# A change to a kernel

A Trainium2 kernel in Tile for eight cores. Each change is traced through the code before it is run; then its result is given, and at the end why.

## The inputs

From the reference program:

~~~python
kernel_name = 'mk_macaron_d1_jaxref_r8_3621d6'
_drawn_inputs = setup_float32
def setup_float32(seed: int=0):
    np.random.seed(seed)
    _w = jnp.asarray
    def _L0_attn_setup():
        import jax, jax.numpy as jnp
        import numpy as np
        B, N, DE, H, DH = (2, 128, 128, 16, 64)
        DK = H * DH
        MIN_EXP = -30.0
        EPS = 0.0001
        key = jax.random.key(0)
        ks = jax.random.split(key, 8)
        def g(i, shape, sc=1.0):
            return jax.random.normal(ks[i], shape, jnp.float32) * sc
        freqs = 10000.0 ** (-np.arange(DH // 2, dtype=np.float64) / (DH // 2))
        omega = jnp.asarray(np.tile(freqs[None, :], (H, 1)), jnp.float32)
        return {'x': g(0, (B, N, DE)), 'Wq': g(1, (DE, 2 * DK), 1.0 / np.sqrt(DE)), 'Wk': g(2, (DE, 2 * DK), 1.0 / np.sqrt(DE)), 'Wv': g(3, (DE, 2 * DK), 1.0 / np.sqrt(DE)), 'Wo': g(4, (2 * DK, DE), 1.0 / np.sqrt(2 * DK)), 'omega': omega, 'mu_raw': g(5, (H,)) - 2.0, 'sigma_raw': g(6, (H,)), 'eta_raw': jnp.ones((H,), jnp.float32), 'gamma_raw': jnp.ones((H,), jnp.float32), 'tau': jnp.ones((H,), jnp.float32), 'nu_raw': jnp.ones((H,), jnp.float32) * 4.0}
    _L0_attn_in = _L0_attn_setup()
    def _L0_ffn_setup():
        import jax, jax.numpy as jnp
        import numpy as np
        B, S, D = (4, 256, 128)
        E, K = (8, 2)
        H = 176
        key = jax.random.key(0)
        kx, kr, k1, k2, k3 = jax.random.split(key, 5)
        s = 0.02
        return {'x': jax.random.normal(kx, (B, S, D), dtype=jnp.float32), 'w_router': jax.random.normal(kr, (E, D), dtype=jnp.float32) * s, 'w1': jax.random.normal(k1, (E, D, H), dtype=jnp.float32) * s, 'w2': jax.random.normal(k2, (E, H, D), dtype=jnp.float32) * s, 'w3': jax.random.normal(k3, (E, D, H), dtype=jnp.float32) * s}
    _L0_ffn_in = _L0_ffn_setup()
    _d = {'L0_attn_x': _L0_attn_in['x'], 'L0_attn_Wq': _L0_attn_in['Wq'], 'L0_attn_Wk': _L0_attn_in['Wk'], 'L0_attn_Wv': _L0_attn_in['Wv'], 'L0_attn_Wo': _L0_attn_in['Wo'], 'L0_attn_omega': _L0_attn_in['omega'], 'L0_attn_mu_raw': _L0_attn_in['mu_raw'], 'L0_attn_sigma_raw': _L0_attn_in['sigma_raw'], 'L0_attn_eta_raw': _L0_attn_in['eta_raw'], 'L0_attn_gamma_raw': _L0_attn_in['gamma_raw'], 'L0_attn_tau': _L0_attn_in['tau'], 'L0_attn_nu_raw': _L0_attn_in['nu_raw'], 'L0_ffn_w_router': _L0_ffn_in['w_router'], 'L0_ffn_w1': _L0_ffn_in['w1'], 'L0_ffn_w2': _L0_ffn_in['w2'], 'L0_ffn_w3': _L0_ffn_in['w3']}
    _x0 = _d['L0_attn_x']
    _d['L0_attn_x'] = jax.random.normal(jax.random.fold_in(jax.random.key(0), 1), (8, 512, 128), dtype=_x0.dtype)
    del _x0
    return _d
def setup_float32(seed=0):
    import zlib
    import numpy as np
    out = dict(_drawn_inputs(seed))
    spreads = {'L0_attn_eta_raw': (1.0, 0.6),
     'L0_attn_gamma_raw': (1.0, 0.6),
     'L0_attn_tau': (1.0, 0.2),
     'L0_attn_nu_raw': (4.0, 0.6)}
    factors = {'L0_ffn_w_router': 8.0, 'L0_ffn_w1': 8.0, 'L0_ffn_w2': 8.0, 'L0_ffn_w3': 8.0}
    for name, (base, spread) in spreads.items():
        noise = np.random.default_rng([zlib.crc32(name.encode()), seed]).standard_normal(out[name].shape)
        drawn = base * np.exp(spread * noise) if base else spread * noise
        out[name] = jnp.asarray(drawn.astype(out[name].dtype))
    for name, factor in factors.items():
        out[name] = (out[name] * factor).astype(out[name].dtype)
    return out
def setup_inputs():
    return {k: jnp.asarray(v).astype(jnp.bfloat16) for k, v in setup_float32(0).items()}
~~~

## The kernel

This version passes the check below. Parts that the changes do not touch are left out, as marked.

~~~python
import math
import concourse.bass as bass
import concourse.tile as tile
from concourse import mybir
A = mybir.ActivationFunctionType
O = mybir.AluOpType
F32, BF, F32R, I32 = mybir.dt.float32, mybir.dt.bfloat16, mybir.dt.float32r, mybir.dt.int32
GROUPS = [list(range(8))]
C8 = ("core_a", "core_b", "hbm")
NG = 4
MAGIC = 12582912.0
TWO_PI = 2.0 * math.pi
PI_HI = 6.28125
PI_LO = TWO_PI - PI_HI
def input_shard_spec():
    spec = {"L0_attn_x": (None, C8, None), "L0_attn_omega": (C8, None)}
    for n in ("mu_raw", "sigma_raw", "eta_raw", "gamma_raw", "tau", "nu_raw"):
        spec["L0_attn_" + n] = (C8,)
    return spec
def kernel(tc, ins, outs):
    nc = tc.nc
    V, S, P, T = nc.vector, nc.scalar, nc.gpsimd, nc.tensor
# ... lines 23 to 25 left out
    EN = mybir.EngineType
    ACT, PE_, DVE_, POOL_ = EN.Activation, EN.PE, EN.DVE, EN.Pool
    with ExitStack() as es:
        es.enter_context(tc.manual_schedule(engines={ACT, PE_, DVE_, POOL_}))
        cst = es.enter_context(tc.tile_pool(name="cst", bufs=1))
        wk = es.enter_context(tc.tile_pool(name="wk", bufs=2))
        wk1 = es.enter_context(tc.tile_pool(name="wk1", bufs=1))
        wk3 = es.enter_context(tc.tile_pool(name="wk3", bufs=3))
        px = es.enter_context(tc.tile_pool(name="px", bufs=3, space=bass.MemoryType.PSUM))
        pt = es.enter_context(tc.tile_pool(name="pt", bufs=2, space=bass.MemoryType.PSUM))
        pm = es.enter_context(tc.tile_pool(name="pm", bufs=2, space=bass.MemoryType.PSUM))
        py = es.enter_context(tc.tile_pool(name="py", bufs=1, space=bass.MemoryType.PSUM))
        def mmt(shape, dtype=F32):
            return pm.tile(shape, dtype, name="mm", tag="mm")
        xb = cst.tile([128, NG, 128], BF, name="xb")
        w1 = cst.tile([128, 8, 176], BF, name="w1")
        w3 = cst.tile([128, 8, 176], BF, name="w3")
        w2 = cst.tile([128, 11, 128], BF, name="w2")
        prm = cst.tile([128, 6, 2], BF, name="prm")
        omrow = cst.tile([1, 2, 2, 32], BF, name="omrow")
        wr_b = cst.tile([8, 128], BF, name="wr_b")
        wq = cst.tile([128, 2, 128], BF, name="wq")
        wkk = cst.tile([128, 2, 128], BF, name="wkk")
        wv = cst.tile([128, 2, 128], BF, name="wv")
        wo = cst.tile([128, 2, 128], BF, name="wo")
# ... lines 51 to 53 left out
        def load_param(eng, k):
            eng.dma_start(out=prm[:, k, :], in_=ins["L0_attn_" + names[k]][:].unsqueeze(0).to_broadcast([128, 2]))
# ... lines 56 to 66 left out
        identf = cst.tile([128, 128], F32, name="identf")
        identb = cst.tile([128, 128], BF, name="identb")
# ... lines 69 to 71 left out
        P.affine_select(out=identf[:], in_=identf[:], pattern=[[-1, 128]], compare_op=O.not_equal, fill=1.0, base=0, channel_multiplier=1)
        for k in range(2, 5):
            load_param(nc.gpsimd, k)
        iot = wk.tile([128, 512], I32, name="iot", tag="L")
        sgn = cst.tile([128, 1], F32, name="sgn")
# ... lines 77 to 79 left out
        io = wk.tile([128, 2, 512], I32, name="io", tag="L")
        sel = cst.tile([128, 2, 2], BF, name="sel")
# ... lines 82 to 85 left out
        mhalf = cst.tile([128, 1], F32, name="mhalf")
        V.memset(mhalf[:], -0.5)
        halfpi = cst.tile([128, 1], F32, name="halfpi")
        V.memset(halfpi[:], math.pi / 2)
        onesb = cst.tile([128, 128], BF, name="onesb")
        V.memset(onesb[:], 1.0)
        cen = cst.tile([128, 128], BF, name="cen")
        V.tensor_copy(identb[:], identf[:])
        V.tensor_scalar(cen[:], identf[:], -1.0 / 128.0, None, O.add)
        AX = mybir.AxisListType.X
        def exp_tanh(ex, df):
            S.activation(ex, df, A.Tanh, scale=0.5)
        def exp_of_tanh(ex, tmp):
            V.tensor_scalar(tmp, ex, -1.0, 1.0, O.mult, O.add)
            V.reciprocal(tmp, tmp)
            V.scalar_tensor_tensor(out=ex, in0=ex, scalar=1.0, in1=tmp, op0=O.add, op1=O.mult)
        TSETS = ((0, 2), (2, 5), (5, 8), (8, 11))
        def ffn_experts(n, xTb, gt, wa, wb, finish, po, scl, on_act, idle=None):
            hg = wk.tile([128, 4, 1408], BF, name="f_hg", tag="DG")
            late1, late2 = [], []
            def tr(k, c):
                lo, hi = TSETS[c]
                ph = mmt([128, hi - lo, 128], BF)
                for j in range(lo, hi):
                    T.transpose(ph[:, j - lo, :], hg[:, k, 128 * j : 128 * j + 128], identb[:])
                hT = wk3.tile([128, 3, 128], BF, name="f_hT", bufs=5)
                if on_act(k, c):
                    S.copy(hT[:, 0 : hi - lo, :], ph[:])
                else:
                    V.tensor_copy(hT[:, 0 : hi - lo, :], ph[:])
                late2.append((k, c, hT))
            def w2mm(k, c, hT):
                lo, hi = TSETS[c]
                for j in range(lo, hi):
                    T.matmul(po[0][:, k, :], hT[:, j - lo, :], w2[:, j, :], start=(k == 0 and j == 0), stop=(k == n - 1 and j == 10), skip_group_check=True)
                if c == 3:
                    finish(k, po[0][:, k, :])
            def pgate(c, k):
                if idle and (c, k) == (2, 0):
                    idle()
                pg = pt.tile([128, 352], F32, name="pg", tag="pp")
                T.matmul(pg[:], xTb[:, k, :], wa[:, 2 * c : 2 * c + 2, :].rearrange("p e h -> p (e h)"))
                sg = wk3.tile([128, 352], F32, name="f_sg")
                S.activation(sg[:], pg[:], A.Silu, scale=scl[:, k : k + 1])
                return sg
            items = [(c, k) for k in range(n) for c in range(4)]
            nxt = pgate(*items[0])
            for i, (c, k) in enumerate(items):
                if True:
# ... lines 135 to 137 left out
                    pu = px.tile([128, 352], F32, name="pu", tag="xp")
# ... lines 139 to 164 left out
            yield
        def run(gen):
            for _ in gen:
                pass
        def exchange(dst, src, **pat):
            with tc.collective(replica_groups=GROUPS, shared_outs=[dst], sems=1) as cc:
                inc = cc.remote_dma_broadcast_einops(dst, src, remote_sem=cc.sems[0], **pat)
                cc.wait_inc(cc.sems[0], inc, acquire=[dst])
        dtf = cst.tile([128, 2, 512], F32, name="dtf")
        xTb1 = cst.tile([128, NG, 128], F32R, name="xTb1")
        gt1 = cst.tile([128, NG, 8], F32, name="gt1")
        x1 = cst.tile([128, NG, 128], F32, name="x1")
        wr_ = wk.tile([128, 2, 8, 176], F32R, name="w13r", tag="DG")
        CS = cst.tile([128, 2, 512], BF, name="CS")
        ang = wk1.tile([128, 512], F32, name="ang", tag="M1")
        rn = wk1.tile([128, 512], F32, name="rn", tag="M2")
        mv1 = cst.tile([128, 4, 2], F32, name="mv1")
        rs1 = cst.tile([128, 4], F32, name="rs1")
        st = wk.tile([128, 4, 6], F32, name="ln_st")
# ... lines 184 to 186 left out
        xTr = wk1.tile([128, NG, 128], BF, name="xTr", tag="SQ")
# ... lines 188 to 192 left out
        wrT_b = cst.tile([128, 8], BF, name="wrT_b")
        V.tensor_copy(wrT_b[:], ps[:])
        wrT = cst.tile([128, 8], F32, name="wrT")
        V.tensor_copy(wrT[:], ps[:])
        cenf = cst.tile([128, 128], F32, name="cenf")
        for g in range(NG):
            V.bn_aggr(out=mv1[:, g, :], in_=st[:, g, :])
        V.tensor_scalar(rs1[:], mv1[:, :, 1], 1e-5, None, O.add)
        P.tensor_tensor(out=rs1[:], in0=rs1[:], in1=mhalf[:].to_broadcast([128, 4]), op=O.pow)
        P.iota(iot[:], pattern=[[1, 512]], base=0, channel_multiplier=0)
        pc = px.tile([128, 512], F32, name="pc", tag="xp")
        T.matmul(pc[:], cen[:], xTr[:].rearrange("p g t -> p (g t)"))
        pl = pt.tile([128, NG + 1, 8], F32, name="pl", tag="pp")
        T.matmul(pl[:, NG, :], onesb[:], wrT_b[:])
        for g in range(NG):
            T.matmul(pl[:, g, :], xTr[:, g, :], wrT_b[:])
        warm = px.tile([128, 512], F32, name="warm", tag="xp")
        for _ in range(2):
            T.matmul(warm[:], identb[:], xTr[:].rearrange("p g t -> p (g t)"))
        em = cst.tile([128, 2], F32, name="em")
        ab = cst.tile([128, 4, 2], F32, name="ab")
        S.copy(xTb1[:].rearrange("p g t -> p (g t)"), pc[:])
        for c in range(4):
            P.tensor_copy(wr_[:, 1, 2 * c : 2 * c + 2], w3[:, 2 * c : 2 * c + 2])
        S.activation(em[:], prm[:, 0, :], A.Tanh, scale=0.5)
        S.copy(wr_[:, 0, 0:2], w1[:, 0:2])
        lg = wk.tile([128, 4, 8], F32, name="f_lg")
        top = wk.tile([128, 4, 8], F32, name="f_top")
        ex = wk.tile([128, 4, 8], F32, name="f_ex")
        df = wk.tile([128, 4, 8], F32, name="f_df")
        sm8 = wk.tile([128, 4, 8], F32, name="f_sm8")
        sm1 = wk.tile([128, 4], F32, name="f_sm")
        B8 = [128, 4, 8]
        V.tensor_tensor(out=lg[:], in0=mv1[:, :, 0:1].to_broadcast(B8), in1=pl[:, NG : NG + 1, :].to_broadcast(B8), op=O.mult)
        V.tensor_tensor(out=lg[:], in0=pl[:, 0:NG, :], in1=lg[:], op=O.subtract)
        for g in range(NG):
            V.max(top[:, g, :], lg[:, g, :])
        V.tensor_tensor(out=df[:], in0=lg[:], in1=top[:, :, 0:1].to_broadcast(B8), op=O.subtract)
        V.tensor_tensor(out=df[:], in0=df[:], in1=rs1[:].unsqueeze(2).to_broadcast(B8), op=O.mult)
        exp_tanh(ex[:], df[:])
        V.tensor_copy(wr_[:, 0, 2:4], w1[:, 2:4])
        V.tensor_tensor(out=gt1[:], in0=lg[:], in1=top[:, :, 1:2].to_broadcast(B8), op=O.is_ge)
        exp_of_tanh(ex[:], sm8[:])
        V.reduce_sum(out=sm1[:], in_=ex[:], axis=AX)
        V.tensor_tensor(out=gt1[:], in0=gt1[:], in1=ex[:], op=O.mult)
        V.reciprocal(sm1[:], sm1[:])
        V.scalar_tensor_tensor(out=sm1[:], in0=sm1[:], scalar=0.5, in1=rs1[:], op0=O.mult, op1=O.mult)
        V.tensor_tensor(out=gt1[:], in0=gt1[:], in1=sm1[:].unsqueeze(2).to_broadcast(B8), op=O.mult)
        V.tensor_copy(wr_[:, 0, 4:6], w1[:, 4:6])
        V.tensor_copy(wr_[:, 0, 6:8], w1[:, 6:8])
        om = cst.tile([128, 1], F32, name="om")
        P.iota(io[:, 0, :], pattern=[[-1, 512]], base=384, channel_multiplier=1)
        P.iota(io[:, 1, :], pattern=[[1, 512]], base=0, channel_multiplier=-1)
        P.tensor_copy(cenf[:], cen[:])
        wrTc = cst.tile([128, 8], F32, name="wrTc")
        mu = cst.tile([128, 2], F32, name="mu")
        nmu = cst.tile([128, 2], F32, name="nmu")
        sp = cst.tile([128, 4, 2], F32, name="sp")
        mask = cst.tile([128, 128], F32, name="mask")
        P.memset(mask[:], 0.0)
        P.affine_select(out=mask[:], in_=mask[:], pattern=[[-1, 128]], compare_op=O.is_ge, fill=-1e20, base=0, channel_multiplier=1)
        P.tensor_scalar(dtf[:], io[:], 0.0, None, O.max)
        def gathered(k):
            return (xT0[:, k] if k < 2 else xT1[:, k - 2]).rearrange("p r f -> p (r f)")
        xT0 = cst.tile([128, 2, 8, 64], BF, name="xT0")
        xT1 = cst.tile([128, 6, 8, 64], BF, name="xT1")
        st1 = cst.tile([128, 4, 6], F32, name="st1")
        mvs = cst.tile([128, 4, 2], F32, name="mvs")
        rss = cst.tile([128, 4], F32, name="rss")
        def share(g0, g1, dst):
            n = g1 - g0
            for k in range(g0, g1):
                V.bn_aggr(out=mvs[:, k, :], in_=st1[:, k, :])
            V.tensor_scalar(rss[:, g0:g1], mvs[:, g0:g1, 1], 1e-5, None, O.add)
            P.tensor_tensor(out=rss[:, g0:g1], in0=rss[:, g0:g1], in1=mhalf[:].to_broadcast([128, n]), op=O.pow)
            yield
            xn = wk.tile([128, 3, 128], BF, name="a_xn")
            for k in range(n):
                V.tensor_scalar(xn[:, k, :], x1[:, g0 + k, :], mvs[:, g0 + k, 0:1], rss[:, g0 + k : g0 + k + 1], O.subtract, O.mult)
            yield
            pT = mmt([128, n, 128], BF)
            for k in range(n):
                T.transpose(pT[:, k, :], xn[:, k, :], identb[:])
            yield
            mine = cst.tile([128, 2 * n, 64], BF, name=f"mine{g0}")
            V.tensor_copy(mine[:].rearrange("p b f -> p (b f)"), pT[:].rearrange("p n t -> p (n t)"))
            exchange(dst[:], mine[:], repeat="R p b f -> S p b R f")
        def finish1(k, po):
            V.tensor_tensor(out=x1[:, k, :], in0=po, in1=xb[:, k, :], op=O.add)
            V.bn_stats(out=st1[:, k, :], in_=x1[:, k, :])
        def warmup():
            for _ in range(2):
                T.matmul(warm[:], identb[:], xTr[:].rearrange("p g t -> p (g t)"))
        share0 = share(0, 1, xT0)
        share1 = share(1, 4, xT1)
        e1 = ffn_experts(NG, xTb1, gt1, wr_[:, 0], wr_[:, 1], finish1, [py.tile([128, 4, 128], F32, name="po", tag="yp")], rs1, lambda k, c: k < NG - 1 or c == 0, warmup)
        rmu = cst.tile([128, 2], F32, name="rmu")
        nA = cst.tile([128, 2], F32, name="nA")
        AB = cst.tile([128, 2], F32, name="AB")
        ncoef = cst.tile([128, 2], F32, name="ncoef")
        cz = cst.tile([128, 2], F32, name="cz")
        rc = cst.tile([128, 2], F32, name="rc")
        rc32 = cst.tile([128, 2], F32, name="rc32")
        nrc = cst.tile([128, 2], F32, name="nrc")
        chain = iter((
            lambda: V.tensor_scalar(mu[:], em[:], 0.5, 0.5 + 1e-4, O.mult, O.add),
            lambda: V.tensor_scalar(nmu[:], mu[:], -1.0, None, O.mult),
            lambda: V.reciprocal(rmu[:], mu[:]),
            lambda: V.tensor_scalar(rmu[:], rmu[:], -0.5, None, O.mult),
            lambda: V.tensor_scalar(sp[:], prm[:, 1:5, :], 0.0, None, O.max),
        ))
        def step1(n):
            for _ in range(n):
                next(e1)
                next(chain, lambda: None)()
        cls, tmp = {}, {}
        def tables_a(h, j):
            hs = slice(h, h + 1)
            if j == 0:
                cls[h] = wk.tile([128, 2, 512], F32, name="cl", tag=("RO", "cl")[h])
            P.tensor_scalar(cls[h][:, j, :], dtf[:, j, :], nmu[:, hs], -30.0, O.mult, O.max)
# ... lines 314 to 317 left out
        V.tensor_tensor(out=om[:], in0=pom[:], in1=sgn[:], op=O.mult)
# ... lines 319 to 323 left out
        V.scalar_tensor_tensor(out=ang[:], in0=rn[:], scalar=-PI_HI, in1=ang[:], op0=O.mult, op1=O.add)
# ... lines 325 to 327 left out
        V.scalar_tensor_tensor(out=ang[:], in0=rn[:], scalar=-PI_LO, in1=ang[:], op0=O.mult, op1=O.add)
# ... lines 329 to 339 left out
        M = cst.tile([128, 256], BF, name="M")
        wvT = cst.tile([128, 2, 128], BF, name="wvT")
# ... lines 342 to 361 left out
        EK = cst.tile([128, 2, 512], F32R, name="EK")
        EI = cst.tile([128, 2, 512], F32R, name="EI")
        RT = cst.tile([128, 2, 512], F32, name="RT")
        RA = cst.tile([128, 2, 512], F32, name="RA")
        TT = cst.tile([128, 2, 512], F32, name="TT")
        def tables_e(h):
            cl = cls[h]
            S.activation(EK[:, h, :], cl[:, 1, :], A.Exp)
            S.activation(EI[:, h, :], cl[:, 0, :], A.Exp, scale=-1.0)
        def tables_c(h):
            hs = slice(h, h + 1)
            cl = cls[h]
            e2 = wk.tile([128, 512], F32, name="e2", tag="G")
            S.activation(e2[:], cl[:, 0, :], A.Exp, scale=2.0)
            lv = wk.tile([128, 512], F32, name="lv")
            S.activation(lv[:], e2[:], A.Ln, scale=nA[:, hs], bias=AB[:, hs])
            tmp[h] = (e2, lv)
        def tables_s(h):
            e2, lv = tmp[h]
            P.tensor_tensor(out=e2[:], in0=cls[h][:, 0, :], in1=lv[:], op=O.subtract)
        def tables_b(h):
            hs = slice(h, h + 1)
            e2, lv = tmp[h]
            S.activation(RT[:, h, :], e2[:], A.Exp, bias=nlnu[:, hs])
            P.tensor_copy(RA[:, h, 0:128], RT[:, h, 384:512])
            P.tensor_copy(RA[:, h, 128:512], RT[:, h, 128:512])
        def tables_d(h):
            hs = slice(h, h + 1)
            e2, lv = tmp[h]
            V.tensor_scalar(TT[:, h, :], lv[:], rc32[:, hs], None, O.mult)
            V.scalar_tensor_tensor(out=TT[:, h, 384:512], in0=mask[:], scalar=nrc[:, hs], in1=TT[:, h, 384:512], op0=O.mult, op1=O.add)
        S.activation(ab[:], prm[:, 1:5, :], A.Abs)
        S.preload_act_table_set("natural_log_exp_and_others")
        nlnu = cst.tile([128, 2], F32, name="nlnu")
        OFF = [0, 1024, 128, 512]
        NU = 16
        B = {}
        U = {}
# ... lines 400 to 402 left out
        def proj(b, k):
            if k == 0:
                B[b] = Batch()
                B[b].QK = wk.tile([128, 2, 2, 512], BF, name="QK")
                B[b].p = [None] * 4
            xt = gathered(b)
            j, c = divmod(k, 2)
            B[b].p[k] = mmt([128, 512])
            T.matmul(B[b].p[k][:], (wq, wkk)[j][:, c, :], xt)
        def proj_e(b, k):
            j, c = divmod(k, 2)
            S.activation(B[b].QK[:, c, j, :], B[b].p[k][:], A.Copy, scale=(1.0, -2.0)[j])
        def vproj(b, half):
            if half == 0:
                B[b].Vp = wk3.tile([128, 4, 256], BF, name="Vp", bufs=4)
                B[b].pv = [None, None]
            xt = gathered(b)
            p1 = mmt([128, 512])
            for k in range(2):
                J = 2 * half + k
                T.matmul(p1[:, 256 * k : 256 * k + 256], xt[:, 128 * J : 128 * J + 128], M[:])
            B[b].pv[half] = p1
        def vproj_e(b, half):
            S.copy(B[b].Vp[:, 2 * half : 2 * half + 2, :].rearrange("p j m -> p (j m)"), B[b].pv[half][:])
        def squares(b, k):
            if k == 0:
                B[b].SQ = wk1.tile([128, 2, 2, 512], BF, name="SQ")
            j, c = divmod(k, 2)
            P.tensor_tensor(out=B[b].SQ[:, c, j, :], in0=B[b].QK[:, c, j, :], in1=B[b].QK[:, c, j, :], op=O.mult)
        def norms(b):
            B[b].pn = mmt([128, 2, 4, 2])
            for j in range(2):
                for I in range(4):
                    for c in range(2):
                        T.matmul(B[b].pn[:, j, I, :], B[b].SQ[:, c, j, 128 * I : 128 * I + 128], sel[:, j, :], start=(c == 0), stop=(c == 1))
        def norms_e(b):
            B[b].nrm = wk.tile([128, 2, 4, 2], F32, name="nrm")
            V.tensor_copy(B[b].nrm[:], B[b].pn[:])
        def diag(b, h, j, eng=P):
            if h == 0 and j == 0:
                B[b].DG = wk.tile([128, 2, 2, 4, 128], F32R, name="DG")
            eng.tensor_tensor(
                out=B[b].DG[:, h, j, :, :],
                in0=identf[:].unsqueeze(1).to_broadcast([128, 4, 128]),
                in1=B[b].nrm[:, j, :, h].unsqueeze(2).to_broadcast([128, 4, 128]),
                op=O.mult,
            )
        def rope_mul(b, k):
            m = wk1.tile([128, 2, 2, 512], BF, name=f"M{k + 1}")
            if k == 0:
                B[b].m = []
            B[b].m.append(m)
            V.tensor_tensor(out=m[:].rearrange(f4), in0=B[b].QK[:].rearrange(f4), in1=CS[:, k, :].unsqueeze(1).to_broadcast([128, 4, 512]), op=O.mult)
        def rope_add(b, k):
            if k == 0:
                B[b].RO = wk.tile([128, 2, 2, 512], BF, name="RO")
                V.tensor_tensor(out=B[b].RO[:, 0], in0=B[b].m[0][:, 0], in1=B[b].m[1][:, 1], op=O.subtract)
            else:
                V.tensor_tensor(out=B[b].RO[:, 1], in0=B[b].m[0][:, 1], in1=B[b].m[1][:, 0], op=O.add)
        ROWS = (((0, 2), 0), ((3,), 512), ((1,), 1024))
        def scores(u, between=None):
            b, h = divmod(u, 2)
            RO, DG = B[b].RO, B[b].DG
# ... lines 466 to 469 left out
            for rows, o0 in ROWS:
                bk = px.tile([128, 512], F32, name="xp", tag="xp")
# ... lines 472 to 490 left out
        def maha(u):
            L = U[u].L = wk.tile([128, 1280], F32, name="L")
            for bk, w, tab, o0 in U[u].bk:
                V.scalar_tensor_tensor(out=L[:, o0 : o0 + w], in0=bk[:, 0:w], scalar=0.0, in1=tab, op0=O.max, op1=O.mult)
        def logs(u):
            S.activation(U[u].L[:], U[u].L[:], A.Ln, bias=1.0)
        def logits(u):
            h = u % 2
            L = U[u].L
            U[u].mx = wk.tile([128, 4], F32, name="mx")
            for I in (3, 2, 1, 0):
                n = 128 * (I + 1)
                sl = slice(OFF[I], OFF[I] + n)
                V.tensor_tensor_reduce(out=L[:, sl], in0=L[:, sl], in1=TT[:, h, 512 - n : 512], scale=ncoef[:, h : h + 1], scalar=3.0e38, op0=O.add, op1=O.min, accum_out=U[u].mx[:, I : I + 1])
        def exps(u, rows):
            if rows[0] == 3:
                U[u].Pb = wk.tile([128, 1280], BF, name="Pb")
                U[u].sm = wk.tile([128, 4], F32, name="sm")
            for I in rows:
                n = 128 * (I + 1)
                sl = slice(OFF[I], OFF[I] + n)
                S.activation(U[u].Pb[:, sl], U[u].L[:, sl], A.Exp, bias=U[u].mx[:, I : I + 1], scale=-1.0, accum_out=U[u].sm[:, I : I + 1])
        def recip(u):
            V.reciprocal(U[u].sm[:], U[u].sm[:])
        def diag_r(u):
            U[u].DR = wk.tile([128, 4, 128], BF, name="DR")
            P.tensor_tensor(out=U[u].DR[:], in0=identf[:].unsqueeze(1).to_broadcast([128, 4, 128]), in1=U[u].sm[:].unsqueeze(2).to_broadcast([128, 4, 128]), op=O.mult)
        JS = ((0,), (1, 3), (2,))
        def ptrans(u, k):
            if k == 0:
                U[u].pp, U[u].PT = {}, {}
            pp = U[u].pp[k] = pt.tile([128, 512], F32, name="pp", tag="pp")
            w = 0
            for J in JS[k]:
                for I in range(J, 4):
                    T.matmul(pp[:, w : w + 128], U[u].Pb[:, OFF[I] + 128 * J : OFF[I] + 128 * J + 128], U[u].DR[:, I, :])
                    w += 128
        def ptrans_e(u, k):
            PT = U[u].PT[k] = wk3.tile([128, 512], BF, name="PT", bufs=4)
            w = sum(512 - 128 * J for J in JS[k])
            if k == 2:
                V.tensor_copy(PT[:, 0:w], U[u].pp[k][:, 0:w])
            else:
                S.copy(PT[:, 0:w], U[u].pp[k][:, 0:w])
        def values(u, k):
            b, h = divmod(u, 2)
            if h == 0 and k == 0:
                B[b].yp = py.tile([128, 512], F32, name="yp", tag="yp")
            w = 0
            for J in JS[k]:
                n = 512 - 128 * J
                T.matmul(B[b].yp[:, 128 * J : 512], B[b].Vp[:, J, 128 * h : 128 * h + 128], U[u].PT[k][:, w : w + n], start=(h == 0 and J == 0), stop=(h == 1 and J == 2), skip_group_check=True)
                w += n
        ysrc = {}
        yrcv = [cst.tile([128, 8, 2, 64], BF, name=f"yrcv{g}") for g in range(NG)]
        def y_out(b):
            g, bb = divmod(b, 2)
            if bb == 0:
                ysrc[g] = wk.tile([128, 2, 8, 64], BF, name="ysrc")
            V.tensor_copy(ysrc[g][:, bb, :, :].rearrange("p r f -> p (r f)"), B[b].yp[:])
            if bb == 1:
                exchange(yrcv[g][:], ysrc[g][:], rearrange="R p b S f -> S p R b f")
        x2 = cst.tile([128, NG, 128], F32, name="x2")
        xTb2 = cst.tile([128, NG, 128], BF, name="xTb2")
        gt2 = cst.tile([128, NG, 8], F32, name="gt2")
        ob = cst.tile([128, NG, 128], BF, name="ob")
        mv2 = cst.tile([128, NG, 2], F32, name="mv2")
        rs2 = cst.tile([128, NG], F32, name="rs2")
        xsum = {}
        def x2_sum(g):
            pr = xsum[g] = mmt([128, 128])
            for r in range(8):
                T.matmul(pr[:], yrcv[g][:, r].rearrange("p b f -> p (b f)"), identb[:], start=(r == 0), stop=(r == 7))
        def x2_add(g):
            V.tensor_tensor(out=x2[:, g, :], in0=xsum[g][:], in1=x1[:, g, :], op=O.add)
            st2 = wk.tile([128, 6], F32, name="st2")
            V.bn_stats(out=st2[:], in_=x2[:, g, :])
            V.bn_aggr(out=mv2[:, g, :], in_=st2[:])
        class Route:
            def __init__(self, g0, g1):
                self.gs, self.n = slice(g0, g1), g1 - g0
                self.g0 = g0
            def std(self):
                rs = rs2[:, self.gs]
                V.tensor_scalar(rs, mv2[:, self.gs, 1], 1e-5, None, O.add)
                P.tensor_tensor(out=rs, in0=rs, in1=mhalf[:].to_broadcast([128, self.n]), op=O.pow)
            def turn(self):
                n = self.n
                pT = self.pT = mmt([128, n, 128])
                for k in range(n):
                    T.transpose(pT[:, k, :], x2[:, self.g0 + k, :], identf[:])
            def turned(self, eng):
                n, pT = self.n, self.pT
                self.xTf = wk1.tile([128, 3, 128], F32, name="f_xTf")
                eng(self.xTf[:, 0:n, :], pT[:])
            def logit(self, eng):
                n = self.n
                pc = mmt([128, n, 128])
                self.pc = pc
                T.matmul(pc[:].rearrange("p g t -> p (g t)"), cenf[:], self.xTf[:, 0:n, :].rearrange("p g t -> p (g t)"))
                if eng is not None:
                    eng(xTb2[:, self.gs, :], pc[:])
                self.pl = mmt([128, n, 8])
                for k in range(n):
                    T.matmul(self.pl[:, k, :], self.xTf[:, k, :], wrTc[:])
            def gate1(self, tanh):
                n, pl, gt = self.n, self.pl, gt2[:, self.gs, :]
                top = wk.tile([128, 4, 8], F32, name="f_top")
                df = wk.tile([128, 4, 8], F32, name="f_df")[:, 0:n, :]
                self.ex = wk.tile([128, 4, 8], F32, name="f_ex")[:, 0:n, :]
                for k in range(n):
                    V.max(top[:, k, :], pl[:, k, :])
                V.tensor_tensor(out=df, in0=pl[:], in1=top[:, 0:n, 0:1].to_broadcast([128, n, 8]), op=O.subtract)
                V.tensor_tensor(out=df, in0=df, in1=rs2[:, self.gs].unsqueeze(2).to_broadcast([128, n, 8]), op=O.mult)
                self.tanh = tanh
                if tanh:
                    exp_tanh(self.ex, df)
                else:
                    S.activation(self.ex, df, A.Exp)
                V.tensor_tensor(out=gt, in0=pl[:], in1=top[:, 0:n, 1:2].to_broadcast([128, n, 8]), op=O.is_ge)
            def gate2(self):
                n, gt = self.n, gt2[:, self.gs, :]
                sm = wk.tile([128, 4], F32, name="f_sm")[:, 0:n]
                if self.tanh:
                    exp_of_tanh(self.ex, wk.tile([128, 4, 8], F32, name="f_sm8")[:, 0:n, :])
                V.reduce_sum(out=sm, in_=self.ex, axis=AX)
                V.tensor_tensor(out=gt, in0=gt, in1=self.ex, op=O.mult)
                V.reciprocal(sm, sm)
                V.scalar_tensor_tensor(out=sm, in0=sm, scalar=0.5, in1=rs2[:, self.gs], op0=O.mult, op1=O.mult)
                V.tensor_tensor(out=gt, in0=gt, in1=sm.unsqueeze(2).to_broadcast([128, n, 8]), op=O.mult)
        def finish2(g, po):
            V.tensor_tensor(out=ob[:, g, :], in0=po, in1=x2[:, g, :], op=O.add)
            og = cst.tile([128, 8, 128], BF, name=f"og{g}")
            exchange(og[:], ob[:, g, :], repeat="R p f -> S p R f")
            for bb in range(2):
                eng = nc.sync if g < NG - 1 or bb == 0 else nc.scalar
                eng.dma_start(out=out[2 * g + bb, :, :].rearrange("(r f) d -> f r d", f=64), in_=og[64 * bb : 64 * bb + 64, :, :])
        def filler(n):
            f = pt.tile([128, 512], F32, name="fill", tag="pp")
            for _ in range(n):
                T.matmul(f[:], identb[:], w1[:, 0:3, :].rearrange("p e h -> p (e h)")[:, 0:512])
        def squares_v(b, k):
            if k == 0 and b > 0:
                B[b].SQ = wk1.tile([128, 2, 2, 512], BF, name="SQ")
            j, c = divmod(k, 2)
            V.tensor_tensor(out=B[b].SQ[:, c, j, :], in0=B[b].QK[:, c, j, :], in1=B[b].QK[:, c, j, :], op=O.mult)
        B[0] = Batch()
        B[0].QK = wk.tile([128, 2, 2, 512], BF, name="QK")
        B[0].SQ = wk1.tile([128, 2, 2, 512], BF, name="SQ")
        B[0].p = [px.tile([128, 512], F32, name="p0", tag="xp") if k < 3 else pt.tile([128, 512], F32, name="p0", tag="pp") for k in range(4)]
        for k in range(4):
            T.matmul(B[0].p[k][:], (wq, wkk)[k // 2][:, k % 2, :], gathered(0))
        for k in range(4):
            proj_e(0, k)
        S.activation(ab[:], ab[:], A.Exp, scale=-1.0)
        S.activation(ab[:], ab[:], A.Ln, bias=1.0)
        P.tensor_tensor(out=sp[:], in0=sp[:], in1=ab[:], op=O.add)
        P.tensor_tensor(out=nA[:], in0=sp[:, 0, :], in1=rmu[:], op=O.mult)
        P.tensor_tensor(out=AB[:], in0=sp[:, 1, :], in1=sp[:, 2, :], op=O.add)
        P.tensor_tensor(out=AB[:], in0=AB[:], in1=nA[:], op=O.subtract)
        P.tensor_scalar(ncoef[:], sp[:, 3, :], 64.0, 0.5, O.add, O.mult)
        P.tensor_tensor(out=ncoef[:], in0=ncoef[:], in1=prm[:, 5, :], op=O.mult)
        P.tensor_scalar(cz[:], ncoef[:], 0.0, 1e-12, O.is_equal, O.mult)
        P.tensor_tensor(out=ncoef[:], in0=ncoef[:], in1=cz[:], op=O.add)
        for k in range(2, 4):
            S.activation(B[0].SQ[:, k % 2, 1, :], B[0].p[k][:], A.Square, scale=-2.0)
        m = B[0].m = [wk1.tile([128, 2, 2, 512], BF, name=f"M{t + 1}") for t in range(2)]
        def rope0(t, j):
            V.tensor_tensor(out=m[t][:, :, j, :], in0=B[0].QK[:, :, j, :], in1=CS[:, t, :].unsqueeze(1).to_broadcast([128, 2, 512]), op=O.mult)
# ... lines 660 to 690 left out
        def between0(i):
            if i == 0:
                next(share1)
            else:
                proj(1, 2)
                proj(1, 3)
# ... lines 697 to 714 left out
        def between1(i):
            if i == 0:
                norms(1)
            else:
                vproj(0, 0)
# ... lines 720 to 738 left out
        def between2(i):
            proj(2, 2 + i)
# ... lines 741 to 757 left out
        def between3(i):
            if i == 0:
                ptrans(0, 0)
                ptrans(0, 1)
            else:
                norms(2)
# ... lines 764 to 779 left out
        rope_add(2, 1)
        ptrans_e(0, 2)
        recip(1)
        diag_r(1)
# ... lines 784 to 792 left out
        vproj(3, 1)
        def act_copy(o, i):
            S.copy(o, i)
        def dve_copy(o, i):
            V.tensor_copy(o, i)
        r01, r2, r3 = Route(0, 2), Route(2, 3), Route(3, 4)
        for s in range(3, NU):
            even = s % 2 == 0
            qb = (s + 5) // 2 if not even and (s + 5) // 2 < 8 else None
            vb = s // 2 + 2 if even and s // 2 + 2 < 8 else None
            nb = (s + 3) // 2 if not even and (s + 3) // 2 < 8 else None
            db = (s + 1) // 2 if not even and (s + 1) // 2 < 8 else None
            eb = s // 2 + 1 if even and s // 2 + 1 < 8 else None
            new, mid, old = (s if 0 <= s < NU else None), (s - 1 if 1 <= s <= NU else None), (s - 2 if s >= 2 else None)
            if old is not None:
                ptrans(old, 0)
                ptrans_e(old, 0)
                ptrans(old, 1)
                ptrans_e(old, 1)
            if NU - 3 <= s < NU - 1:
                x2_sum(s - (NU - 3))
            if s == NU - 1:
                r01.turn()
            if not even and s // 2 + 2 < 8:
                vproj_e(s // 2 + 2, 1)
            if even and s // 2 + 2 < 8:
                proj_e(s // 2 + 2, 2)
            if new is not None and s > 0:
                maha(new)
            if even and s >= 4:
                y_out(s // 2 - 2)
            if eb is not None:
                diag(eb, 0, 0)
                diag(eb, 0, 1)
            if vb is not None:
                squares(vb, 0)
                squares(vb, 1)
            if nb is not None:
                squares(nb, 3)
            if db is not None:
                diag(db, 1, 0)
                diag(db, 1, 1)
            def late(i):
                if i == 0:
                    ptrans(s - 2, 2)
                    if nb is not None:
                        norms(nb)
            if new is not None and 0 < s < NU - 1:
                scores(s + 1, late)
            if mid is not None and mid > 0:
                logits(mid)
                exps(mid, (3, 2, 1, 0))
            if s == NU - 1:
                r01.turned(dve_copy)
            if NU - 3 <= s < NU - 1:
                x2_add(s - (NU - 3))
                if s == NU - 2:
                    r01.std()
            if s == NU - 1:
                ptrans(old, 2)
            if nb is not None:
                rope_mul(nb, 0)
                rope_mul(nb, 1)
            if eb is not None:
                rope_add(eb, 0)
                rope_add(eb, 1)
            if mid is not None:
                recip(mid)
                diag_r(mid)
            if vb is not None:
                squares(vb, 2)
            if old is not None:
                ptrans_e(old, 2)
            if new is not None and s > 0:
                logs(new)
            if nb is not None:
                norms_e(nb)
            if qb is not None:
                proj(qb, 0)
                proj_e(qb, 0)
                proj(qb, 1)
                proj_e(qb, 1)
            elif not even and s < NU:
                filler(2)
            if even and vb is None and s < NU:
                filler(2)
            if vb is not None:
                proj(vb, 3)
                proj_e(vb, 3)
                vproj(vb, 0)
                vproj_e(vb, 0)
            if old is not None:
                values(old, 0)
                values(old, 1)
                values(old, 2)
            if qb is not None:
                proj(qb, 2)
            if vb is not None:
                vproj(vb, 1)
        z = NU - 2
        y_out(6)
        ptrans(z, 0)
        ptrans_e(z, 0)
        ptrans(z, 1)
        ptrans_e(z, 1)
        r01.logit(None)
        logits(NU - 1)
        exps(NU - 1, (3, 2, 1, 0))
        dve_copy(xTb2[:, 0:2, :], r01.pc[:])
        r01.gate1(False)
        S.preload_act_table_set("silu_and_others")
        ptrans(z, 2)
        ptrans_e(z, 2)
        x2_sum(2)
        for k in range(3):
            values(z, k)
        z = NU - 1
        recip(z)
        U[z].DR = wk.tile([128, 4, 128], BF, name="DR")
        V.tensor_tensor(out=U[z].DR[:], in0=identf[:].unsqueeze(1).to_broadcast([128, 4, 128]), in1=U[z].sm[:].unsqueeze(2).to_broadcast([128, 4, 128]), op=O.mult)
        r01.gate2()
        x2_add(2)
        r2.std()
        ptrans(z, 0)
        ptrans_e(z, 0)
        ptrans(z, 1)
        PT = U[z].PT[1] = wk3.tile([128, 512], BF, name="PT", bufs=4)
        V.tensor_copy(PT[:], U[z].pp[1][:])
        r2.turn()
        r2.turned(dve_copy)
        ptrans(z, 2)
        PT = U[z].PT[2] = wk3.tile([128, 512], BF, name="PT", bufs=4)
        S.copy(PT[:, 0:256], U[z].pp[2][:, 0:256])
        for k in range(3):
            values(z, k)
        po2 = []
        e2 = ffn_experts(NG, xTb2, gt2, w1, w3, finish2, po2, rs2, lambda k, c: k < NG - 1 or c == 0)
        def advance(n):
            for _ in range(n):
                next(e2)
        y_out(7)
        po2.append(py.tile([128, 4, 128], F32, name="po", tag="yp"))
        advance(1)
        r2.logit(act_copy)
        advance(2)
        r2.gate1(True)
        advance(2)
        r2.gate2()
        advance(1)
        x2_sum(3)
        advance(1)
        x2_add(3)
        r3.std()
        advance(1)
        r3.turn()
        r3.turned(dve_copy)
        advance(1)
        r3.logit(act_copy)
        advance(1)
        r3.gate1(True)
        advance(1)
        r3.gate2()
        run(e2)
~~~

## The check

Each version is built for the chip and then run in the instruction-level simulator with its race detector on. The run must end, and the outputs must be finite and agree with the reference within bounds. A version can fail by a data race, a semaphore race, a deadlock, NaN or inf, wrong values, a read of memory that it has not written, or a refusal by the build. The simulator fills memory that was never written with NaN and refuses most reads of bytes that still belong to an earlier tile. Tile gives a tile its slot at its first write; tiles of one tag take their slots in the order in which the code first writes them, while other ready work may be reordered; a deadlock over slots is found when the kernel is built. The race detector takes semaphore waits and drains, with what follows from them, as order. Queue order serves between TensorE's matmuls and transposes, except in the row-tile case below; on another engine it does not order a compute instruction's write after an earlier compute instruction's read, whatever the distance. It also counts as data races, when nothing orders them, two engines on one PSUM bank and 32-partition quadrant, reads included; two matmuls from different row tiles of one tiling mode into one bank and quadrant; and two Pool instructions in which different Q7 cores both read or both write the same 16 partitions, the cores being counted from each operand's start partition. A wait on an engine's compute instruction covers its earlier compute instructions. Most reads of SBUF or PSUM bytes last written under another tensor's name are refused, padding included.

## Change 1, to the kernel above

~~~diff
--- before.py
+++ after.py
@@ -108,7 +108,7 @@
                 ph = mmt([128, hi - lo, 128], BF)
                 for j in range(lo, hi):
                     T.transpose(ph[:, j - lo, :], hg[:, k, 128 * j : 128 * j + 128], identb[:])
-                hT = wk3.tile([128, 3, 128], BF, name="f_hT", bufs=5)
+                hT = wk3.tile([128, 4, 128], BF, name="f_hT", bufs=5)
                 if on_act(k, c):
                     S.copy(hT[:, 0 : hi - lo, :], ph[:])
                 else:
@@ -221,7 +221,7 @@
         ex = wk.tile([128, 4, 8], F32, name="f_ex")
         df = wk.tile([128, 4, 8], F32, name="f_df")
         sm8 = wk.tile([128, 4, 8], F32, name="f_sm8")
-        sm1 = wk.tile([128, 4], F32, name="f_sm")
+        sm1 = cst.tile([128, 4], F32, name="sm1")
         B8 = [128, 4, 8]
         V.tensor_tensor(out=lg[:], in0=mv1[:, :, 0:1].to_broadcast(B8), in1=pl[:, NG : NG + 1, :].to_broadcast(B8), op=O.mult)
         V.tensor_tensor(out=lg[:], in0=pl[:, 0:NG, :], in1=lg[:], op=O.subtract)
@@ -233,11 +233,10 @@
         V.tensor_copy(wr_[:, 0, 2:4], w1[:, 2:4])
         V.tensor_tensor(out=gt1[:], in0=lg[:], in1=top[:, :, 1:2].to_broadcast(B8), op=O.is_ge)
         exp_of_tanh(ex[:], sm8[:])
+        V.tensor_tensor(out=gt1[:], in0=gt1[:], in1=ex[:], op=O.mult)
         V.reduce_sum(out=sm1[:], in_=ex[:], axis=AX)
-        V.tensor_tensor(out=gt1[:], in0=gt1[:], in1=ex[:], op=O.mult)
         V.reciprocal(sm1[:], sm1[:])
         V.scalar_tensor_tensor(out=sm1[:], in0=sm1[:], scalar=0.5, in1=rs1[:], op0=O.mult, op1=O.mult)
-        V.tensor_tensor(out=gt1[:], in0=gt1[:], in1=sm1[:].unsqueeze(2).to_broadcast(B8), op=O.mult)
         V.tensor_copy(wr_[:, 0, 4:6], w1[:, 4:6])
         V.tensor_copy(wr_[:, 0, 6:8], w1[:, 6:8])
         om = cst.tile([128, 1], F32, name="om")
@@ -278,7 +277,7 @@
             V.tensor_copy(mine[:].rearrange("p b f -> p (b f)"), pT[:].rearrange("p n t -> p (n t)"))
             exchange(dst[:], mine[:], repeat="R p b f -> S p b R f")
         def finish1(k, po):
-            V.tensor_tensor(out=x1[:, k, :], in0=po, in1=xb[:, k, :], op=O.add)
+            V.scalar_tensor_tensor(out=x1[:, k, :], in0=po, scalar=sm1[:, k : k + 1], in1=xb[:, k, :], op0=O.mult, op1=O.add)
             V.bn_stats(out=st1[:, k, :], in_=x1[:, k, :])
         def warmup():
             for _ in range(2):
@@ -556,6 +555,7 @@
         ob = cst.tile([128, NG, 128], BF, name="ob")
         mv2 = cst.tile([128, NG, 2], F32, name="mv2")
         rs2 = cst.tile([128, NG], F32, name="rs2")
+        sm2 = cst.tile([128, NG], F32, name="sm2")
         xsum = {}
         def x2_sum(g):
             pr = xsum[g] = mmt([128, 128])
@@ -610,16 +610,15 @@
                 V.tensor_tensor(out=gt, in0=pl[:], in1=top[:, 0:n, 1:2].to_broadcast([128, n, 8]), op=O.is_ge)
             def gate2(self):
                 n, gt = self.n, gt2[:, self.gs, :]
-                sm = wk.tile([128, 4], F32, name="f_sm")[:, 0:n]
+                sm = sm2[:, self.gs]
                 if self.tanh:
                     exp_of_tanh(self.ex, wk.tile([128, 4, 8], F32, name="f_sm8")[:, 0:n, :])
+                V.tensor_tensor(out=gt, in0=gt, in1=self.ex, op=O.mult)
                 V.reduce_sum(out=sm, in_=self.ex, axis=AX)
-                V.tensor_tensor(out=gt, in0=gt, in1=self.ex, op=O.mult)
                 V.reciprocal(sm, sm)
                 V.scalar_tensor_tensor(out=sm, in0=sm, scalar=0.5, in1=rs2[:, self.gs], op0=O.mult, op1=O.mult)
-                V.tensor_tensor(out=gt, in0=gt, in1=sm.unsqueeze(2).to_broadcast([128, n, 8]), op=O.mult)
         def finish2(g, po):
-            V.tensor_tensor(out=ob[:, g, :], in0=po, in1=x2[:, g, :], op=O.add)
+            V.scalar_tensor_tensor(out=ob[:, g, :], in0=po, scalar=sm2[:, g : g + 1], in1=x2[:, g, :], op0=O.mult, op1=O.add)
             og = cst.tile([128, 8, 128], BF, name=f"og{g}")
             exchange(og[:], ob[:, g, :], repeat="R p f -> S p R f")
             for bb in range(2):
@@ -795,7 +794,7 @@
             S.copy(o, i)
         def dve_copy(o, i):
             V.tensor_copy(o, i)
-        r01, r2, r3 = Route(0, 2), Route(2, 3), Route(3, 4)
+        r02, r3 = Route(0, 3), Route(3, 4)
         for s in range(3, NU):
             even = s % 2 == 0
             qb = (s + 5) // 2 if not even and (s + 5) // 2 < 8 else None
@@ -812,7 +811,7 @@
             if NU - 3 <= s < NU - 1:
                 x2_sum(s - (NU - 3))
             if s == NU - 1:
-                r01.turn()
+                x2_sum(2)
             if not even and s // 2 + 2 < 8:
                 vproj_e(s // 2 + 2, 1)
             if even and s // 2 + 2 < 8:
@@ -842,14 +841,13 @@
             if mid is not None and mid > 0:
                 logits(mid)
                 exps(mid, (3, 2, 1, 0))
-            if s == NU - 1:
-                r01.turned(dve_copy)
             if NU - 3 <= s < NU - 1:
                 x2_add(s - (NU - 3))
-                if s == NU - 2:
-                    r01.std()
             if s == NU - 1:
+                x2_add(2)
+                r02.std()
                 ptrans(old, 2)
+                r02.turn()
             if nb is not None:
                 rope_mul(nb, 0)
                 rope_mul(nb, 1)
@@ -863,6 +861,8 @@
                 squares(vb, 2)
             if old is not None:
                 ptrans_e(old, 2)
+            if s == NU - 1:
+                r02.turned(dve_copy)
             if new is not None and s > 0:
                 logs(new)
             if nb is not None:
@@ -889,67 +889,127 @@
                 proj(qb, 2)
             if vb is not None:
                 vproj(vb, 1)
+        WIDE = ((0, 512), (512, 1024), (1024, 1408))
+        items = [(k, c, WIDE[c], range(4 * c, min(4 * c + 4, 11))) for k in range(NG - 1) for c in range(3)]
+        items += [(NG - 1, c, (352 * c, 352 * c + 352), range(*TSETS[c])) for c in range(4)]
+        w1f = w1[:].rearrange("p e h -> p (e h)")
+        w3f = w3[:].rearrange("p e h -> p (e h)")
+        hg2 = wk.tile([128, NG, 1408], BF, name="f_hg", tag="DG")
+        sgs = [wk1.tile([128, 2, 512], F32, name="f_sg2", tag=t) for t in ("M1", "M2")]
+        pgs, hTs = {}, {}
+        def cuts(lo, hi):
+            return [(e, max(lo, 176 * e), min(hi, 176 * e + 176)) for e in range(8) if 176 * e < hi and 176 * e + 176 > lo]
+        def sgt(i):
+            return sgs[i // 2 % 2][:, i % 2, :]
+        def on_pool(i):
+            return items[i][0] < NG - 1 and items[i][1] < 2
+        def pgate(i):
+            if i >= len(items):
+                return
+            k, c, (lo, hi), js = items[i]
+            pgs[i] = px.tile([128, 512], F32, name="pg", tag="xp")
+            T.matmul(pgs[i][:, 0 : hi - lo], xTb2[:, k, :], w1f[:, lo:hi])
+        def silu(i):
+            if i >= len(items):
+                return
+            k, c, (lo, hi), js = items[i]
+            S.activation(sgt(i)[:, 0 : hi - lo], pgs[i][:, 0 : hi - lo], A.Silu, scale=rs2[:, k : k + 1])
+            if on_pool(i):
+                for e, a, b in cuts(lo, hi):
+                    sg = sgt(i)[:, a - lo : b - lo]
+                    P.tensor_tensor(out=sg, in0=sg, in1=gt2[:, k, e : e + 1].to_broadcast([128, b - a]), op=O.mult)
+        def up(i):
+            k, c, (lo, hi), js = items[i]
+            pu = pt.tile([128, 512], F32, name="pu", tag="pp")
+            T.matmul(pu[:, 0 : hi - lo], xTb2[:, k, :], w3f[:, lo:hi])
+            if on_pool(i):
+                V.tensor_tensor(out=hg2[:, k, lo:hi], in0=pu[:, 0 : hi - lo], in1=sgt(i)[:, 0 : hi - lo], op=O.mult)
+            else:
+                for e, a, b in cuts(lo, hi):
+                    V.scalar_tensor_tensor(out=hg2[:, k, a:b], in0=pu[:, a - lo : b - lo], scalar=gt2[:, k, e : e + 1], in1=sgt(i)[:, a - lo : b - lo], op0=O.mult, op1=O.mult)
+        def turn(i):
+            if not 0 <= i < len(items):
+                return
+            k, c, (lo, hi), js = items[i]
+            n = len(js)
+            ph = mmt([128, n, 128], BF)
+            for q, j in enumerate(js):
+                T.transpose(ph[:, q, :], hg2[:, k, 128 * j : 128 * j + 128], identb[:])
+            hTs[i] = wk3.tile([128, 4, 128], BF, name="f_hT", bufs=5)
+            (act_copy if c < 2 else dve_copy)(hTs[i][:, 0:n, :], ph[:])
+        def down(i):
+            if not 0 <= i < len(items):
+                return
+            k, c, (lo, hi), js = items[i]
+            for q, j in enumerate(js):
+                T.matmul(po2[:, k, :], hTs[i][:, q, :], w2[:, j, :], start=(i == 0 and q == 0), stop=(k == NG - 1 and j == 10), skip_group_check=True)
+            if j == 10:
+                finish2(k, po2[:, k, :])
+        def step2(i):
+            if i < len(items):
+                up(i)
+                while ahead[0] <= min(i + 3, ahead[1]):
+                    pgate(ahead[0])
+                    silu(ahead[0])
+                    ahead[0] += 1
+            turn(i - 1)
+            down(i - 3)
         z = NU - 2
         y_out(6)
         ptrans(z, 0)
         ptrans_e(z, 0)
         ptrans(z, 1)
         ptrans_e(z, 1)
-        r01.logit(None)
+        r02.logit(None)
         logits(NU - 1)
         exps(NU - 1, (3, 2, 1, 0))
-        dve_copy(xTb2[:, 0:2, :], r01.pc[:])
-        r01.gate1(False)
+        dve_copy(xTb2[:, 0:3, :], r02.pc[:])
+        r02.gate1(False)
         S.preload_act_table_set("silu_and_others")
         ptrans(z, 2)
         ptrans_e(z, 2)
-        x2_sum(2)
         for k in range(3):
             values(z, k)
         z = NU - 1
         recip(z)
         U[z].DR = wk.tile([128, 4, 128], BF, name="DR")
         V.tensor_tensor(out=U[z].DR[:], in0=identf[:].unsqueeze(1).to_broadcast([128, 4, 128]), in1=U[z].sm[:].unsqueeze(2).to_broadcast([128, 4, 128]), op=O.mult)
-        r01.gate2()
-        x2_add(2)
-        r2.std()
-        ptrans(z, 0)
-        ptrans_e(z, 0)
-        ptrans(z, 1)
-        PT = U[z].PT[1] = wk3.tile([128, 512], BF, name="PT", bufs=4)
-        V.tensor_copy(PT[:], U[z].pp[1][:])
-        r2.turn()
-        r2.turned(dve_copy)
-        ptrans(z, 2)
-        PT = U[z].PT[2] = wk3.tile([128, 512], BF, name="PT", bufs=4)
-        S.copy(PT[:, 0:256], U[z].pp[2][:, 0:256])
+        r02.gate2()
+        for i in range(3):
+            pgate(i)
+        silu(0)
+        PT = U[z].PT = {k: wk3.tile([128, 512], BF, name="PT", bufs=4) for k in range(3)}
+        U[z].pp = {}
+        def ptrans15(k):
+            pp = U[z].pp[k] = pt.tile([128, 512], F32, name="pp", tag="pp")
+            w = 0
+            for J in JS[k]:
+                for I in range(J, 4):
+                    T.matmul(pp[:, w : w + 128], U[z].Pb[:, OFF[I] + 128 * J : OFF[I] + 128 * J + 128], U[z].DR[:, I, :])
+                    w += 128
+        ptrans15(0)
+        ptrans15(1)
+        dve_copy(PT[0][:], U[z].pp[0][:])
+        act_copy(PT[1][:], U[z].pp[1][:])
+        ptrans15(2)
+        dve_copy(PT[2][:, 0:256], U[z].pp[2][:, 0:256])
+        silu(1)
         for k in range(3):
             values(z, k)
-        po2 = []
-        e2 = ffn_experts(NG, xTb2, gt2, w1, w3, finish2, po2, rs2, lambda k, c: k < NG - 1 or c == 0)
-        def advance(n):
-            for _ in range(n):
-                next(e2)
-        y_out(7)
-        po2.append(py.tile([128, 4, 128], F32, name="po", tag="yp"))
-        advance(1)
-        r2.logit(act_copy)
-        advance(2)
-        r2.gate1(True)
-        advance(2)
-        r2.gate2()
-        advance(1)
-        x2_sum(3)
-        advance(1)
-        x2_add(3)
-        r3.std()
-        advance(1)
-        r3.turn()
-        r3.turned(dve_copy)
-        advance(1)
-        r3.logit(act_copy)
-        advance(1)
-        r3.gate1(True)
-        advance(1)
-        r3.gate2()
-        run(e2)
+        yh = ysrc[3][:, 1, :, :].rearrange("p r f -> p (r f)")
+        act_copy(yh[:, 0:256], B[7].yp[:, 0:256])
+        dve_copy(yh[:, 256:512], B[7].yp[:, 256:512])
+        exchange(yrcv[3][:], ysrc[3][:], rearrange="R p b S f -> S p R b f")
+        po2 = py.tile([128, 4, 128], F32, name="po", tag="yp")
+        silu(2)
+        N2 = len(items)
+        ahead = [3, N2 - 5]
+        route3 = {
+            6: lambda: (x2_sum(3), x2_add(3), r3.std()),
+            7: lambda: (r3.turn(), r3.turned(dve_copy), r3.logit(act_copy), r3.gate1(True)),
+            8: lambda: (r3.gate2(), ahead.__setitem__(1, N2 - 1)),
+        }
+        for i in range(N2 + 3):
+            if i in route3:
+                route3[i]()
+            step2(i)
~~~

### Trace

1. Hunks in order.
 - `f_hT` grows from 3 to 4 blocks of 128 bf16, 5 buffers in `wk3`.
 - `sm1` moves from `wk` tag `f_sm` to `cst`.
 - In the first gate the `ex` product moves ahead of `reduce_sum`, and the `sm1` product into `gt1` is removed.
 - `finish1` and `finish2` become `scalar_tensor_tensor` with `sm1`/`sm2` as a [128,1] scalar; `sm2` is new in `cst`.
 - `gate2` writes `sm2`.
 - `r01`, `r2` become `r02 = Route(0, 3)`, with `x2_sum(2)`, `x2_add(2)`, `std`, `turn`, `turned` at s=15.
 - The second `ffn_experts` is replaced by `items`, `pgate`, `silu`, `up`, `turn`, `down`, `step2`, using tags `xp`, `pp`, `mm`, `yp`, `DG`, `M1`, `M2`, `f_hT`.
 - The last unit gets `ptrans15`, and `y_out(7)` is written out over ACT and DVE.

2. Space. `f_hT` adds 256 bytes times 5 = 1280 bytes per partition; `sm1`/`sm2` add little and `f_sm` goes. `f_sg2` is 2*512*4 = 4096 bytes, exactly the `M1`/`M2` tile of 2*2*512 bf16. `hg2` is 4*1408*2 = 11264 bytes, equal to `w13r` in `DG`. The total cannot be formed with lines left out; growth is small.

3. Does removing `sm1` from `gt1` change the values? The middle of `ffn_experts` is left out, but the printed `finish(k, po[0][:, k, :])` is fed by matmuls linear in `hg`, and the gate is a per-token multiplier of it. `sm1` = 0.5*rs1/sum is per token, so `po*sm1 + xb` is algebraically equal. The chain ending in the `sm1` product is issued on DVE before `e1` is stepped, and `sm1` in `cst` is never recycled. `finish1` has one PSUM tensor input, one SBUF tensor and a pointer scalar, which the Trainium skill's PSUM page permits on VectorE.

4. Is everything for `Route(0, 3)` written by s=15? `values(old)` at s=13 has old=11, closing b=5. At s=14 `y_out(5)` has g=2, bb=1 and exchanges into `yrcv[2]`. `x2_sum(2)` follows at s=15, `x2_add(2)` fills `mv2[:,2]`, then `r02.std()` reads `mv2` 0..2, then `turn` reads `x2` 0..2. `pT` is 3*128*4 = 1536 bytes, one bank. All are in order.

5. Tag `mm` has 2 slots. At s=15: `x2_sum(2)` is read by `x2_add(2)`, then `pT` is read by `turned`. Every projection index is None there (`vb` and `qb` stop below 8). Then `r02.logit(None)` holds `pc` and `pl`, exactly two, until `dve_copy(xTb2[:, 0:3, :], r02.pc[:])` and `gate1`; nothing takes `mm` between. Later `ph` is copied at once. Route 3 holds `xsum`, then `pT`, then `pc` (copied) and `pl`. Never three live.

6. Tag `xp` has 3 slots. The three score banks of unit 15 are read by `maha(15)` at s=15. `pgate(0..2)` then take three, read by `silu(0)`, `silu(1)`, `silu(2)`. In `step2`, each `pgate` is followed directly by its `silu`. i=0: pgate(3) takes the slot freed by silu(0). i=5: pgate(8). i=6 and 7: the bound `N2 - 5` = 8 stops. i=8: the bound becomes 12, items 9, 10, 11 go. i=9: item 12. Every slot reader precedes the next writer in program order, so the queues form no cycle.

7. Tag `pp` has 2 slots: `ptrans15(0)` and `(1)`, both copied, then `(2)`, copied; each `pu` is read inside `up`. `PT` has 4 buffers; unit 14's three are read by `values(14)` before the three new ones are written.

8. Is the silu ring overwritten early? `sgt(i)` has four places, by `i // 2 % 2` and `i % 2`. At trip i, `up(i)` comes first, then silu(i+3), which reuses the place of i-1, read at the previous trip. At i=8, items 9, 10, 11 reuse places of 5, 6, 7, all read. Pool's in-place multiply touches only its own place, and Tile places the waits. Old `M1`/`M2` contents, the last rope products, are read by `rope_add(7, ...)` at s=12.

9. Ranges. `cuts(0, 512)`: experts 0, 1, and 2 at 352:512. `cuts(512, 1024)`: 2 at 512:528, 3, 4, 5 at 880:1024. `cuts(1024, 1408)`: 5 at 1024:1056, 6, 7. Complete and disjoint. Transposes: `range(8, 11)` for c=2 covers 1024:1408. For k=3, c=0 turns 0:256 of a written 0:352; c=1 turns 256:640 of 704; c=2 up to 1024 of 1056; c=3 to 1408. `turn(i-1)` follows `up(i)`, so no unwritten bytes of `hg2` are read. At most three or four `hTs` are live against five buffers.

10. Accumulation in `po2`. Only i=0, q=0 has start, clearing the bank's bits; other groups use disjoint columns and overwrite on clear bits, then add. `po2` at 4*128*4 = 2048 bytes is one bank. `down(12)` runs at i=15, the last trip of `range(16)`. `finish2` reads one group while TensorE later writes others: same tensor, same bank, which Tile serializes.

11. Two engines on one bank: `act_copy(yh[:, 0:256], B[7].yp[:, 0:256])` and `dve_copy(yh[:, 256:512], B[7].yp[:, 256:512])`. The Trainium skill says ScalarE and VectorE reads of one bank and quadrant collide even at disjoint columns. Does anything order them? Both name the same tile, and Tile's bank tracking serializes same-bank pairs of two engines within a tensor, so a wait stands between them. `po2` first writes that bank in `down(0)` after both reads, by its single slot.

12. The exchange of `ysrc[3]`. `y_out(6)` creates it and fills bb=0; the two copies fill bb=1; the exchange reads the whole tile afterwards. `x2_sum(3)` at i=6 follows. The `og0` exchange is issued at i=5, earlier than `x2_sum(3)`, but each exchange has its own `cc.wait_inc(..., acquire=[dst])` and all cores issue the same order.

13. Item 9 operands: `xTb2[:, 3]` comes from `r3.logit(act_copy)` at i=7, `rs2[:, 3]` from i=6, `gt2[:, 3]` and `sm2[:, 3]` from i=8; pgate(9) is at i=8 after `gate2`. For k=0..2 `r02.gate2()` precedes `pgate(0)`. Pool's multiply has SBUF operands only. ACT's Exp of `gate1(False)` precedes the Silu preload.

14. Weighing. No certain or possible fault stands. The riskiest new access is the split read of `B[7].yp` by ACT and DVE; it closes because both copies go through one tile, whose bank accesses Tile orders. The forecast is a pass, with residual doubt over space and the lines left out.

Verdict before the run: it passes the check (chance of passing: 86 in 100).

### Result

The version passed the check.

## Why change 1 passed

A near version read memory that it had not written, or went out of bounds:

~~~text
concourse.bass_interp.WorkerFailure: Worker process crashed during simulation: 1 (exit code 1), 2 (exit code 1), 3 (exit code 1), 5 (exit code 1), 6 (exit code 1), 7 (exit code 1)
Worker 1 raised RuntimeError: Attempt to read data for sbuf tensor xTb2_593 (id: 116) accessed memory that's uninitialized
(The other workers' errors are in this exception's `raised`, and on stderr.)
~~~

From that version to this one:

~~~diff
--- before.py
+++ after.py
@@ -949,6 +949,8 @@
             if i < len(items):
                 up(i)
-                pgate(i + 3)
-                silu(i + 3)
+                while ahead[0] <= min(i + 3, ahead[1]):
+                    pgate(ahead[0])
+                    silu(ahead[0])
+                    ahead[0] += 1
             turn(i - 1)
             down(i - 3)
@@ -1002,8 +1004,9 @@
         silu(2)
         N2 = len(items)
+        ahead = [3, N2 - 5]
         route3 = {
             6: lambda: (x2_sum(3), x2_add(3), r3.std()),
             7: lambda: (r3.turn(), r3.turned(dve_copy), r3.logit(act_copy), r3.gate1(True)),
-            8: lambda: r3.gate2(),
+            8: lambda: (r3.gate2(), ahead.__setitem__(1, N2 - 1)),
         }
         for i in range(N2 + 3):
~~~

The new second feed-forward part works ahead: `step2(i)` issues gate matmuls for items up to `i + 3`, three past the item whose `up(i)` it runs. Items 0 to 8 are token groups 0 to 2; items 9 to 12 are group 3. Group 3's `xTb2[:, 3, :]` is written only by `r3.logit(act_copy)` in `route3[7]`.

With N2 = 13, `ahead = [3, N2 - 5]` holds the bound at 8, so trips 6 and 7 issue no gate. `ahead.__setitem__(1, N2 - 1)` raises it to 12 in `route3[8]`, and `step2(8)` then issues items 9, 10 and 11, after the write at trip 7. `gt2[:, 3]` and `sm2[:, 3]` come from `r3.gate2()` at trip 8, before `up(9)` and the last `finish2`.

The near version called `pgate(i + 3)` at every trip. At trip 6 that is `pgate(9)`, whose stationary operand is `xTb2[:, 3, :]`, read one trip too early. Its message names `xTb2_593` as uninitialized, which fits. Item 9 is the only gate issued too early there: item 10 falls at trip 7, after the write.

The deciding rule, that a read of unwritten bytes is refused, comes from the check and the message. For this read Tile adds waits only for writes already issued, so it could not move it later.

On a chip. No chip run of this version is shown, and a pass in the simulator leaves that open.

The trace in hindsight. Step 13 decided it: "pgate(9) is at i=8 after `gate2`" holds, and step 6 supplied the bound of 8 that makes it so. Step 14 ranked the split read of `B[7].yp` as riskiest, while the near version failed at the place step 13 closed. Step 3 rested partly on the left-out middle of `ffn_experts`; step 2 could not form the space total. The result settles both for this build, and reports no race for the two engines' reads in step 11. Tile's bank tracking, as the skill pages' rule on collisions requires, is what orders that pair.

To carry over. When a software pipeline issues work several items ahead and a later group's operands are produced inside the same loop, compute the trip at which the first item of that group is issued and compare it with the trip that writes each operand it reads.
